# A change to a kernel

A Trainium2 kernel in raw Bass. Each change is traced through the code before it is run; then its result is given, and at the end why.

## The inputs

The reference program's inputs, by name, type and shape:

~~~text
x: float32 [8, 256, 256]
cond_2048: float32 [8, 512]
mask_BxSx1_fk1: float32 [8, 256, 1]
L0_cond_ln_g: float32 [256]
L0_cond_ln_b: float32 [256]
L0_cond_ada_w: float32 [768, 512]
L0_cond_ada_b: float32 [768]
L0_cond_in_proj_w: float32 [1024, 256]
L0_cond_conv_w: float32 [512, 4]
L0_cond_conv_b: float32 [512]
L0_cond_x_proj_w: float32 [96, 512]
L0_cond_dt_proj_w: float32 [512, 64]
L0_cond_dt_proj_b: float32 [512]
L0_cond_A_log: float32 [512, 16]
L0_cond_D_param: float32 [512]
L0_cond_out_proj_w: float32 [256, 512]
L1_cond_ln_w: float32 [256]
L1_cond_ln_b: float32 [256]
L1_cond_Wq: float32 [256, 256]
L1_cond_bq: float32 [256]
L1_cond_Wk: float32 [256, 256]
L1_cond_bk: float32 [256]
L1_cond_Wv: float32 [256, 256]
L1_cond_bv: float32 [256]
L1_cond_W_emb: float32 [512, 512]
L1_cond_b_emb: float32 [512]
L1_cond_ln2_w: float32 [256]
L1_cond_ln2_b: float32 [256]
L1_cond_W_out: float32 [256, 256]
L1_cond_b_out: float32 [256]
~~~

## The kernel

This version passes the check below. Parts that the changes do not touch are left out, as marked.

~~~python
from contextlib import ExitStack
import concourse.bass as bass
from concourse import mybir
F32 = mybir.dt.float32
BF16 = mybir.dt.bfloat16
ALU = mybir.AluOpType
ACT = mybir.ActivationFunctionType
AX = mybir.AxisListType
P = 128
NB, T, D, DI, N = 8, 256, 256, 512, 16
RANK, TAPS, HEADS = 64, 4, 8
DH = D // HEADS
KC = 512 // P
KD = D // P
DC = DI // P
TC = T // P
NQ = 4
UPC = N // NQ
U = DC * UPC
PAD = TAPS - 1
# ... lines 21 to 30 stand in the diff
NROWS = 4 * D + NB * T
COLS = {}
_at = 0
for _name, _n in (("A_log", DC * N), ("conv_w", DC * TAPS), ("conv_b", DC), ("D_par", DC), ("ln_g", KD),
                  ("ln_b", KD), ("ada_b", 2 * KD), ("emb_b", 2 * KD), ("ln1_w", KD), ("ln1_b", KD), ("ln2_w", KD),
                  ("ln2_b", KD), ("mask", NB * TC)):
# ... lines 37 to 56 stand in the diff
    return g - pool_units(g)
def build(nc, a, out):
    ctx = ExitStack()
    with ctx:
        def sb(name, shape):
            return ctx.enter_context(nc.sbuf_tensor(name, shape, F32))
# ... lines 63 to 66 left out
        def sem(name):
            return ctx.enter_context(nc.semaphore(name))
        par = sb("par", [P, NPAR])
        ident = sb("ident", [P, P])
        blockmask = sb("blockmask", [P, P])
        cT = sb("cT", [P, KC, NB])
        win = sb("win", [P, KD, 2 * DI])
        wxp = sb("wxp", [P, DC, RANK + 2 * N])
        wdt = sb("wdt", [ONES_ROW + 1, DI])
        wo = sb("wo", [P, DC, D])
        wqkvo = sb("wqkvo", [P, 4, KD, D])
        diagW = sb("diagW", [P, DC * TAPS, P])
        diagD = sb("diagD", [P, DC, P])
        ones3 = sbb("ones3", [SPLIT, T])
        rows3 = sbb("rows3", [SPLIT, NROWS])
        gb8, gate8 = sb("gb8", [NB, D]), sb("gate8", [NB, D])
        gate = sb("gate", [P, 2, D])
        mods = sb("mods", [P, 4 * KD, NB])
        m0s, m0b = sb("m0s", [P, KD, NB]), sb("m0b", [P, KD, NB])
        m1s, m1b = sb("m1s", [P, KD, NB]), sb("m1b", [P, KD, NB])
        Aneg = sb("Aneg", [P, DC * N])
        mhalf = sb("mhalf", [P, TC])
        xg = sb("xg", [P, XBUF, TC, D])
        st0, mv0 = sb("st0", [P, TC, 6]), sb("mv0", [P, TC, 2])
        ve0, rs0, nb0 = sb("ve0", [P, TC]), sb("rs0", [P, TC]), sb("nb0", [P, TC])
        xhat = sb("xhat", [P, TC, D])
        xnT = xhat
# ... lines 94 to 108 stand in the diff
        st1, mv1 = sb("st1", [P, TC, 6]), sb("mv1", [P, TC, 2])
        ve1, rs1, nb1 = sb("ve1", [P, TC]), sb("rs1", [P, TC]), sb("nb1", [P, TC])
        xh = sb("xh", [P, TC, D])
        xT = sb("xT", [P, KD, T])
        qmax, rq = sb("qmax", [P, TC, HEADS]), sb("rq", [P, TC, HEADS])
        qe = sb("qe", [P, TC, D])
        kmax, ksum, rk = sb("kmax", [P, KD]), sb("ksum", [P, KD]), sb("rk", [P, KD])
        ke = sb("ke", [P, KD, T])
        vm = sb("vm", [P, TC, D])
# ... lines 118 to 122 left out
        bc_dram = nc.dram_tensor("bc_rows", (2, 2 * N, T), F32, kind="Internal").ap()
        gate_dram = nc.dram_tensor("gate_rows", (NB, D), F32, kind="Internal").ap()
        ring = ps("ring", [P, 2, NQ, T])
        YT = ps("YT", [P, TC, P])
        PX = ps("PX", [P, 2, T])
# ... lines 128 to 135 stand in the diff
        s_ld_emb = sem("ld_emb")
        s_ld_win2 = sem("ld_win2")
        s_ld_win = sem("ld_win")
        s_ld_small = sem("ld_small")
        s_ld_w = sem("ld_w")
        s_ld_post = sem("ld_post")
# ... lines 142 to 148 left out
        s_emb_mm = sem("emb_mm")
        s_emb_ready = sem("emb_ready")
# ... lines 151 to 155 left out
        s_rows_ready = sem("rows_ready")
# ... lines 157 to 162 left out
        s_xz_mm = sem("xz_mm")
        s_xin_ready = sem("xin_ready")
        s_zraw_ready = sem("zraw_ready")
        s_conv_mm = sem("conv_mm")
        s_uraw_ready = sem("uraw_ready")
        s_u_ready = sem("u_ready")
# ... lines 169 to 175 stand in the diff
        s_vabs_ready = sem("vabs_ready")
        s_vexp_ready = sem("vexp_ready")
        s_vln_ready = sem("vln_ready")
# ... lines 179 to 188 stand in the diff
        s_hc_dve = sem("hc_dve")
        s_hc_pool = sem("hc_pool")
        s_y_acc = sem("y_acc")
        s_ygT_ready = sem("ygT_ready")
        s_yg_mm = sem("yg_mm")
# ... lines 194 to 212 left out
        s_qrec_ready = sem("qrec_ready")
# ... lines 214 to 222 left out
        s_att_ready = sem("att_ready")
# ... lines 224 to 230 left out
        s_hT_ready = sem("hT_ready")
        s_o_mm = sem("o_mm")
# ... lines 233 to 246 stand in the diff
            return bank.rearrange("p e t -> p (e t)")
        def over_batches(col):
            return col.unsqueeze(2).to_broadcast([P, col.shape[1], NB])
        block = ctx.enter_context(nc.Block())
        @block.sync
        def _(sp):
            def load_x(b):
                if b >= XBUF:
# ... lines 255 to 279 stand in the diff
                sp.dma_start(gate[:, b % 2, :], gate_dram[b].unsqueeze(0).to_broadcast([P, D])).then_inc(
                    gate_loaded[b % 2], 16)
            def store(b):
                sp.wait_ge(s_fin_ready, b + 1)
                sp.dma_start(out[b].rearrange("(c p) d -> p c d", p=P), x1[:, b % 2]).then_inc(s_out_stored, 16)
            def load_seg(tile, src, seg, n, sem):
                sp.dma_start(tile, src[:, seg:seg + n].rearrange("(k p) e -> p k e", p=P)).then_inc(sem, 16)
            sp.dma_start(cT[:, :, :], a["cT"].rearrange("(k p) b -> p k b", p=P)).then_inc(s_ld_par, 16)
            sp.dma_start(par[:, :], a["par"]).then_inc(s_ld_par, 16)
            load_x(0)
            load_seg(adaT[:, :, 0], a["ada_wT"], 0, D, s_ld_ada)
            load_seg(adaT[:, :, 1], a["ada_wT"], D, D, s_ld_ada)
            sp.dma_start(ident[:, :], a["ident"]).then_inc(s_ld_ident, 16)
            load_seg(win[:, :, 0:DI], a["in_wT"], 0, DI, s_ld_win)
            load_seg(win[:, :, DI:2 * DI], a["in_wT"], DI, DI, s_ld_win2)
            sp.wait_ge(s_pool_const, 3)
            for p in THIRDS:
                sp.dma_start(split_f[p:p + 1, :], a["rows"]).then_inc(s_ld_small, 16)
            sp.dma_start(wxp[:, :, :], a["xp_wT"].rearrange("(k p) e -> p k e", p=P)).then_inc(s_ld_w, 16)
            sp.dma_start(wdt[0:RANK, :], a["dt_wT"]).then_inc(s_ld_w, 16)
# ... lines 300 to 314 stand in the diff
            load_gate(0)
            load_gate(1)
            for b in range(1, NB + 3):
                if b < NB:
# ... lines 319 to 321 left out
                if b + 2 < NB:
                    load_x(b + 2)
                if b + 1 < NB and b >= 1:
                    load_gate(b + 1)
            sp.wait_ge(s_out_stored, 16 * NB)
        @block.gpsimd
        def _(pool):
            nc.gpsimd.memset(split_f, 0.0).then_inc(s_pool_const, 1)
            pool.wait_ge(s_pool_const, 1)
            nc.gpsimd.memset(wdt[RANK:ONES_ROW, :], 0.0).then_inc(s_pool_const, 1)
# ... lines 332 to 355 left out
            def rstd(ready, b, mv, ve, rs, nb, ve_sem, rs_sem, nbp_sem):
                pool.wait_ge(ready, 2 * TC * (b + 1))
                nc.gpsimd.tensor_scalar(ve[:, :], mv[:, :, 1], EPS, None, ALU.add).then_inc(ve_sem, 1)
# ... lines 359 to 361 left out
                nc.gpsimd.tensor_tensor(nb[:, :], mv[:, :, 0], rs[:, :], ALU.mult).then_inc(nbp_sem, 1)
                pool.wait_ge(nbp_sem, b + 1)
                nc.gpsimd.tensor_scalar(nb[:, :], nb[:, :], -1.0, None, ALU.mult).then_inc(rs_sem, 1)
            def rstd0(b):
# ... lines 366 to 368 left out
            def softplus_sum(b, h):
                pool.wait_ge(s_vln_ready, 2 * b + h + 1)
                half = slice(2 * h, 2 * h + 2)
                nc.gpsimd.tensor_tensor(dt[:, b % 2, half], dt[:, b % 2, half], vln[:, half], ALU.add).then_inc(
# ... lines 373 to 380 stand in the diff
                nc.gpsimd.memset(dt[:, b % 2, half, 0:1], BIG).then_inc(s_dt_ready, 1)
            def softplus_0(b):
# ... lines 383 to 410 stand in the diff
                nc.gpsimd.tensor_tensor(x1[:, b % 2], x1[:, b % 2], xg[:, b % XBUF], ALU.add).then_inc(s_x1_ready, 1)
            def rstd1(b):
# ... lines 413 to 415 left out
            def rstd2(b):
                if b >= 1:
# ... lines 418 to 431 stand in the diff
        @block.scalar
        def _(act):
            def setup():
                act.wait_ge(s_ld_par, 32)
                nc.scalar.activation(cT[:, :, :], cT[:, :, :], ACT.Silu).then_inc(s_sc_ready, 1)
                nc.scalar.activation(Aneg[:, :], pcol("A_log"), ACT.Exp).then_inc(s_aexp_ready, 1)
            def normalize(dst, src, rs, nb, ready):
                for c in range(TC):
                    nc.scalar.activation(dst[:, c, :], src[:, c, :], ACT.Identity, bias=nb[:, c:c + 1],
                                         scale=rs[:, c:c + 1]).then_inc(ready, 1)
            def normalize0(b):
                act.wait_ge(s_rs0_ready, 2 * b + 2)
                if b >= 1:
                    act.wait_ge(s_xz_mm, 4 * b)
                normalize(xhat, xg[:, b % XBUF], rs0, nb0, s_xhat_ready)
            def modulated(b):
# ... lines 448 to 450 left out
                for k in range(KD):
                    nc.scalar.activation(xnT[:, k, :], PX[:, k, :], ACT.Identity, bias=m0b[:, k, b:b + 1],
                                         scale=m0s[:, k, b:b + 1]).then_inc(s_xn_ready, 1)
            def copy_x(b, h):
                act.wait_ge(s_xz_mm, 4 * b + h + 1)
# ... lines 456 to 459 left out
                nc.scalar.activation(vln[:, 2 * h:2 * h + 2, :], xz_bank(b, h)[:, :, :], ACT.Copy).then_inc(s_xin_ready, 1)
            def copy_u(b, h):
                act.wait_ge(s_conv_mm, 2 * b + h + 1)
                if b >= 2:
                    act.wait_ge(s_y_acc, U * (b - 2) + U - UPC + 1)
                for e in range(2):
                    dc = 2 * h + e
# ... lines 467 to 494 stand in the diff
                if b >= 2:
                    act.wait_ge(s_da_ready, U * (b - 1))
                    act.wait_ge(s_dt_ready, 2 * (b - 1))
                nc.scalar.activation(dt[:, b % 2, half], PX[:, :, :], ACT.Relu).then_inc(s_vpos_ready, 1)
                act.wait_ge(s_conv_mm, 2 * b + 2)
                nc.scalar.activation(vln[:, half], PX[:, :, :], ACT.Abs).then_inc(s_vabs_ready, 1)
                act.wait_ge(s_vabs_ready, 2 * b + h + 1)
# ... lines 502 to 535 stand in the diff
                if b >= 1:
                    act.wait_ge(s_out_mm, b)
                nc.scalar.activation(yg[:, 2 * h:2 * h + 2, :], PY[:, :, :], ACT.Copy).then_inc(s_yg_ready, 1)
            def normalize1(b):
# ... lines 540 to 543 left out
            def normalize2(b):
# ... lines 545 to 547 left out
            def norm1(b):
# ... lines 549 to 573 left out
            def silu_h(b):
                act.wait_ge(s_yT_mm, b + 1)
                act.wait_ge(s_emb_ready, 1 + 3 * KD)
                for k in range(KD):
                    nc.scalar.activation(xT[:, k, :], PZ[:, k, :], ACT.Silu, bias=m1b[:, k, b:b + 1],
                                         scale=m1s[:, k, b:b + 1]).then_inc(s_hT_ready, 1)
            def copy_x_0(b):
                copy_x(b, 0)
            def copy_x_1(b):
                copy_x(b, 1)
            def copy_yg_0(b):
                copy_yg(b, 0)
            def copy_yg_1(b):
                copy_yg(b, 1)
            def copy_u_0(b):
                copy_u(b, 0)
            def copy_u_1(b):
                copy_u(b, 1)
            def softplus_parts_0(b):
# ... lines 593 to 602 stand in the diff
                    silu_z(b)
                if b >= 3:
                    silu_h(b - 3)
# ... lines 606 to 623 stand in the diff
            def stats(b, src, st, mv, ready):
                for c in range(TC):
                    V.bn_stats(st[:, c, :], src[:, c, :]).then_inc(ready, 1)
                for c in range(TC):
                    dve.wait_ge(ready, 2 * TC * b + TC)
                    V.bn_aggr(mv[:, c, :], st[:, c, :]).then_inc(ready, 1)
            def stats0(b):
                dve.wait_ge(x_loaded[b % XBUF], 16 * (b // XBUF + 1))
                if b >= 1:
                    dve.wait_ge(s_ve0_ready, b)
                    dve.wait_ge(s_rs0_ready, 2 * b)
                stats(b, xg[:, b % XBUF], st0, mv0, s_st0_ready)
# ... lines 636 to 661 stand in the diff
                dve.wait_ge(s_out_mm, b + 1)
                dve.wait_ge(gate_loaded[b % 2], 16 * (b // 2 + 1))
                if b >= 2:
                    dve.wait_ge(s_out_stored, 16 * (b - 1))
                V.tensor_tensor(x1[:, b % 2], PY[:, :, :], gate[:, b % 2, :].unsqueeze(1).to_broadcast([P, TC, D]),
                                ALU.mult).then_inc(s_gated, 1)
            def stats1(b):
# ... lines 669 to 672 left out
            def max_qk(b):
                dve.wait_ge(s_q_mm, b + 1)
                heads = PY[:, :, :].rearrange("p c (h e) -> p (c h) e", h=HEADS)
                V.tensor_reduce(qmax[:, :, :].rearrange("p c h -> p (c h)"), heads, AX.X,
                                ALU.max).then_inc(s_qmax_ready, 1)
                dve.wait_ge(s_k_mm, b + 1)
                V.tensor_reduce(kmax[:, :], PZ[:, :, :], AX.X, ALU.max, negate=True).then_inc(s_kmax_ready, 1)
# ... lines 680 to 723 left out
            def setup_rows():
# ... lines 725 to 739 left out
                V.tensor_copy(rows3[low:SPLIT, :], split_f[low:SPLIT]).then_inc(s_rows_ready, 1)
                dve.wait_ge(s_rows_ready, 1)
            def setup_gate8():
                dve.wait_ge(s_emb_mm, 1)
                dve.wait_ge(s_ld_emb, 64)
                V.tensor_tensor(gate8[:, :], PY[0:NB, 0, :], gb8[:, :], ALU.add).then_inc(s_gate8_ready, 1)
            def add_emb_bias():
                dve.wait_ge(s_emb_mm, 2)
                pm = PZ[:, 0, 0:2 * KD * NB].rearrange("p (j b) -> p j b", b=NB)
                V.tensor_tensor(mods[:, 2 * KD:4 * KD, :], pm, over_batches(pcol("emb_b")),
                                ALU.add).then_inc(s_emb_ready, 1)
                dve.wait_ge(s_emb_ready, 1)
                for k in range(KD):
                    for dst, w in ((m1s, "ln2_w"), (m1b, "ln2_b")):
                        V.tensor_scalar(dst[:, k, :], mods[:, 2 * KD + k, :], 1.0, pcol(w, k, k + 1), ALU.add,
                                        ALU.mult).then_inc(s_emb_ready, 1)
                dve.wait_ge(s_emb_ready, 1 + 2 * KD)
# ... lines 757 to 770 stand in the diff
                if g == -21:
# ... lines 772 to 780 stand in the diff
            M = nc.tensor.matmul
            def transposes(dst, src):
                for k in range(2):
                    for c in range(2):
                        ins = nc.tensor.transpose(dst[:, k, P * c:P * c + P], src[:, c, P * k:P * k + P], ident[:, :])
                return ins
            def setup_mods(pm, w, lo):
                for j in range(2 * KD):
                    for k in range(KC):
                        ins = M(pm[:, j, :], w[:, k, lo + j // KD, P * (j % KD):P * (j % KD) + P], cT[:, k, :],
                                start=(k == 0), stop=(k == KC - 1))
                return ins
            def setup_ada():
                pe.wait_ge(s_sc_ready, 1)
                pe.wait_ge(s_ld_ada, 32)
                pm = PX[:, 0, 0:2 * KD * NB].rearrange("p (j b) -> p j b", b=NB)
# ... lines 797 to 806 stand in the diff
            def transpose_x(b):
                pe.wait_ge(s_xhat_ready, TC * (b + 1))
                if b == 0:
# ... lines 810 to 816 stand in the diff
                    pe.wait_ge(s_xn_ready, KD * (b + 1))
                if b == 0:
                    if h == 0:
                        pe.wait_ge(s_ld_win, 16)
                    if h == 2:
                        pe.wait_ge(s_ld_win2, 16)
# ... lines 823 to 831 stand in the diff
                        for k in range(KD):
                            ins = M(xz_bank(b, h)[:, e, :], win[:, k, lo:lo + P], xnT[:, k, :], start=(k == 0),
                                    stop=(k == KD - 1))
                else:
                    c = h - 2
                    for k in range(KD):
                        ins = M(flat(xz_bank(b, h)), xnT[:, k, P * c:P * c + P], win[:, k, DI:2 * DI], start=(k == 0),
                                stop=(k == KD - 1))
                ins.then_inc(s_xz_mm, 1)
            def convolve(b, h):
# ... lines 842 to 845 left out
                elif b >= 1 and h == 0:
                    pe.wait_ge(s_xin_ready, 2 * b + 2)
                elif b >= 1:
                    pe.wait_ge(s_uraw_ready, 2 * b + 1)
                for e in range(2):
                    dc = 2 * h + e
                    dst = conv_bank(b, h)[:, e, :]
                    for s in range(TAPS):
                        ins = M(dst, diagW[:, TAPS * dc + s, :], conv[:, dc, s:s + T], start=(s == 0), stop=(s == TAPS - 1))
# ... lines 855 to 908 stand in the diff
                    if DC * b + dc >= 1:
                        pe.wait_ge(s_ygT_ready, DC * b + dc)
                    for c in range(TC):
                        M(YT[:, c, :], u[:, b % 2, dc, P * c:P * c + P], diagD[:, dc, :], start=(c == 0), stop=False,
                          skip_group_check=True)
                if by_pool(g):
                    pe.wait_ge(s_hc_pool, pool_units(g + 1))
                else:
                    pe.wait_ge(s_hc_dve, dve_units(g + 1))
                for j in range(NQ):
                    for c in range(TC):
                        ins = M(YT[:, c, :], hs[:, g % HBUF, j, P * c:P * c + P], ident[:, :], is_transpose=True,
                                start=False, stop=(q == UPC - 1 and j == NQ - 1 and c == TC - 1), skip_group_check=True)
                ins.then_inc(s_y_acc, 1)
            def transpose_yg(b, h):
                pe.wait_ge(s_ygT_ready, DC * b + 2 * h + 2)
                if b == 0 and h == 0:
                    pe.wait_ge(s_gate8_ready, 1)
                elif h == 0:
                    pe.wait_ge(s_yq_ready, b)
                else:
                    pe.wait_ge(s_yg_ready, 2 * b + 1)
                for e in range(2):
                    for c in range(TC):
                        lo = P * (2 * h + e)
                        ins = nc.tensor.transpose(PY[:, e, P * c:P * c + P], zs[:, b % 2, c, lo:lo + P], ident[:, :])
                ins.then_inc(s_yg_mm, 1)
            def out_proj(b):
                if b == 0:
                    pe.wait_ge(s_ld_post, 16 * 6)
                    pe.wait_ge(s_rows_ready, 1)
                pe.wait_ge(s_yg_ready, 2 * (b + 1))
                for c in range(TC):
                    for k in range(DC):
                        ins = M(PY[:, c, :], yg[:, k, P * c:P * c + P], wo[:, k, :], start=(k == 0),
                                stop=(k == DC - 1))
                ins.then_inc(s_out_mm, 1)
            def transpose_x1(b):
                pe.wait_ge(s_xh_ready, TC * (b + 1))
                if b == 0:
                    pe.wait_ge(s_emb_ready, 1)
                else:
                    pe.wait_ge(s_hT_ready, KD * b)
                transposes(PZ, xh).then_inc(s_x1T_mm, 1)
            def rows(dst, w):
# ... lines 954 to 981 left out
            def k_times_v(b):
                pe.wait_ge(s_kT_ready, b + 1)
                pe.wait_ge(s_qT_ready, b + 1)
                for c in range(TC):
                    for h in range(KD):
                        lo = HEADS * c + HEADS // KD * h
                        M(PZ[:, 1, lo:lo + HEADS // KD], qT[:, h, P * c:P * c + P], blockmask[:, 0::DH], start=True,
                          stop=True)
                for h in range(KD):
                    for c in range(TC):
                        ins = M(PZ[:, 0, P * h:P * h + P], kT[:, c, P * h:P * h + P], vm[:, c, P * h:P * h + P],
                                start=(c == 0), stop=(c == TC - 1))
                ins.then_inc(s_att_mm, 1)
            def q_times_att(b):
                pe.wait_ge(s_att_ready, KD * (b + 1))
                for c in range(TC):
                    for h in range(KD):
                        ins = M(PY[:, c, P * h:P * h + P], qT[:, h, P * c:P * c + P], att[:, h, :], start=True,
                                stop=True)
# ... lines 1001 to 1006 stand in the diff
                pe.wait_ge(s_gated, min(b + 2, NB))
                rows(PY, 3).then_inc(s_o_mm, 1)
# ... lines 1009 to 1012 left out
            def in_proj_2(b):
                in_proj(b, 2)
            def in_proj_3(b):
# ... lines 1016 to 1018 left out
            def convolve_1(b):
                convolve(b, 1)
            def dt_proj_0(b):
# ... lines 1022 to 1051 stand in the diff
           L0_cond_D_param, L0_cond_out_proj_w, L1_cond_ln_w, L1_cond_ln_b, L1_cond_Wq, L1_cond_bq, L1_cond_Wk,
           L1_cond_bk, L1_cond_Wv, L1_cond_bv, L1_cond_W_emb, L1_cond_b_emb, L1_cond_ln2_w, L1_cond_ln2_b,
           L1_cond_W_out, L1_cond_b_out):
# ... lines 1055 to 1061 left out
    par = np.concatenate([
        cols(L0_cond_A_log), cols(L0_cond_conv_w), cols(L0_cond_conv_b), cols(L0_cond_D_param),
        cols(L0_cond_ln_g), cols(L0_cond_ln_b), cols(np.asarray(L0_cond_ada_b)[:2 * D]), cols(L1_cond_b_emb),
# ... lines 1065 to 1084 left out
~~~

## The check

Each version is built for the chip and then run in the instruction-level simulator with its race detector on. The run must end, and the outputs must be finite and agree with the reference within bounds. A version can fail by a data race, a semaphore race, a deadlock, NaN or inf, wrong values, a read of memory that it has not written, or a refusal by the build. The simulator fills memory that was never written with NaN and refuses most reads of bytes that still belong to an earlier tile.

## Change 1, to the kernel above

~~~diff
--- before.py
+++ after.py
@@ -21,10 +21,8 @@
 EPS = 1e-5
 BIG = 1e37
 MASKED = 1e6
-XBUF, HBUF, ABUF = 3, 5, 1
-LAG = 2
-PE_QUARTERS = (3,)
-BEHIND = 2
+XBUF, HBUF = 3, 10
+LAG, BEHIND = 2, 3
 THIRDS = (0, 64, 96)
 SPLIT = THIRDS[-1] + 1
 ONES_ROW = RANK + 2 * N
@@ -37,20 +35,12 @@
     COLS[_name] = (_at, _at + _n)
     _at += _n
 NPAR = _at
-FIRST, LAST = -24, NB * U + 27
+FIRST, LAST = -24, NB * U + 28
 def due(g, slot):
     b, at = divmod(g - slot, U)
     return b if at == 0 and 0 <= b < NB else None
-def by_pe(g):
-    return g % UPC in PE_QUARTERS
 def by_pool(g):
-    return by_pe(g)
-def pe_driven(g):
-    return sum(by_pe(i) for i in range(g))
-def pool_driven(g):
-    return g - pe_driven(g)
-def pe_unit(k):
-    return [g for g in range(NB * U) if by_pe(g)][k]
+    return g % U in (1, 9, 13)
 def pool_units(g):
     return sum(by_pool(i) for i in range(g))
 def dve_units(g):
@@ -94,15 +84,10 @@
         u = sb("u", [P, 2, DC, T])
         zs = sb("zs", [P, 2, TC, DI])
         xdbl = sb("xdbl", [ONES_ROW + 1, T])
-        BT = sb("BT", [P, 2, TC, NQ])
         conv = sb("conv", [P, DC, PAD + T])
         vln = conv[:, :, PAD:]
         dt, dtu = sb("dt", [P, 2, DC, T]), sb("dtu", [P, 2, DC, T])
-        dtuT = sb("dtuT", [P, 2, TC, DI])
-        diagB = sb("diagB", [P, 2, TC, NQ, P])
-        Br = sb("Br", [P, 2, N - NQ * len(PE_QUARTERS), T])
-        Cr = sb("Cr", [P, 2, N, T])
-        da = sb("da", [P, ABUF, NQ, T])
+        Br, Cr = sb("Br", [P, N, T]), sb("Cr", [P, N, T])
         hs = sb("hs", [P, HBUF, NQ, T])
         yg = sb("yg", [P, DC, T])
         x1 = sb("x1", [P, 2, TC, D])
@@ -128,8 +113,9 @@
         PY = ps("PY", [P, 2, T])
         PZ = ps("PZ", [P, 2, T])
         split_f = hs[0:SPLIT, 0:3].rearrange("p s n t -> p (s n t)")
-        adaT = Cr[:, 1, 0:3 * KC, :].rearrange("p (k s) e -> p k s e", k=KC)
-        embT = Br[:, 1, 0:2 * KC, :].rearrange("p (k s) e -> p k s e", k=KC)
+        adaT = hs[:, 5:7].rearrange("p s n t -> p (s n t)").rearrange("p (k s e) -> p k s e", k=KC, s=2)
+        gateT = wo
+        embT = wqkvo[:, :, :, :].rearrange("p w k e -> p (w k e)").rearrange("p (k s e) -> p k s e", k=KC, s=2)
         s_ld_par = sem("ld_par")
         s_ld_ident = sem("ld_ident")
         s_ld_ada = sem("ld_ada")
@@ -169,7 +155,6 @@
         s_z_ready = sem("z_ready")
         s_xp_mm = sem("xp_mm")
         s_xdbl_ready = sem("xdbl_ready")
-        s_BT_ready = sem("BT_ready")
         s_bc_stored = sem("bc_stored")
         s_dt_mm = sem("dt_mm")
         s_vpos_ready = sem("vpos_ready")
@@ -179,10 +164,6 @@
         s_dt_sum = sem("dt_sum")
         s_dtu_ready = sem("dtu_ready")
         s_dt_ready = sem("dt_ready")
-        s_dtuT_mm = sem("dtuT_mm")
-        s_dtuT_ready = sem("dtuT_ready")
-        s_diagB_ready = sem("diagB_ready")
-        s_dbu_mm = sem("dbu_mm")
         s_dbu_pool = sem("dbu_pool")
         s_da_ready = sem("da_ready")
         s_scan_done = sem("scan_done")
@@ -233,14 +214,13 @@
         s_fin_ready = sem("fin_ready")
         x_loaded = [sem(f"x_loaded{i}") for i in range(XBUF)]
         gate_loaded = [sem(f"gate_loaded{i}") for i in range(2)]
-        b_loaded = [[sem(f"b_loaded{i}_{q}") for q in range(UPC - len(PE_QUARTERS))] for i in range(2)]
-        c_loaded = [[sem(f"c_loaded{i}_{q}") for q in range(UPC)] for i in range(2)]
+        b_loaded, c_loaded = [sem(f"b_loaded{q}") for q in range(UPC)], [sem(f"c_loaded{q}") for q in range(UPC)]
         s_out_stored = sem("out_stored")
         def pcol(name, lo=0, hi=None):
             s, e = COLS[name]
             return par[:, s + lo:(e if hi is None else s + hi)]
         def xz_bank(b, h):
-            return (PX, PY, PZ, ring[:, 1, 0:2, :])[h] if b == 0 else PX
+            return (PX, PY, PZ, ring[:, 1, 0:2, :])[h] if b == 0 else (PX, PX, PZ, PZ)[h]
         def conv_bank(b, h):
             return (PX, PY)[h] if b == 0 else PX
         def flat(bank):
@@ -255,25 +235,33 @@
                     sp.wait_ge(s_x1_ready, b - XBUF + 1)
                 sp.dma_start(xg[:, b % XBUF], a["x"][b].rearrange("(c p) d -> p c d", p=P)).then_inc(
                     x_loaded[b % XBUF], 16)
+            def broadcast_b(b, q):
+                if b >= 1:
+                    sp.wait_ge(s_dbu_pool, U * b - UPC + q + 1)
+                sp.dma_start(Br[:, NQ * q:NQ * q + NQ],
+                             bc_dram[b % 2, NQ * q:NQ * q + NQ].unsqueeze(0).to_broadcast([P, NQ, T])).then_inc(b_loaded[q], 16)
+            def broadcast_c(b, q):
+                if b >= 1:
+                    last = U * b - UPC + q
+                    if by_pool(last):
+                        sp.wait_ge(s_hc_pool, pool_units(last + 1))
+                    else:
+                        sp.wait_ge(s_hc_dve, dve_units(last + 1))
+                sp.dma_start(Cr[:, NQ * q:NQ * q + NQ],
+                             bc_dram[b % 2, N + NQ * q:N + NQ * q + NQ].unsqueeze(0).to_broadcast([P, NQ, T])).then_inc(
+                                 c_loaded[q], 16)
             def broadcast_bc(b):
-                if b >= 2:
-                    sp.wait_ge(s_dbu_pool, pool_driven(U * (b - 1)))
-                    sp.wait_ge(s_hc_dve, dve_units(U * (b - 1)))
-                    sp.wait_ge(s_hc_pool, pool_units(U * (b - 1)))
-                if b == 1:
-                    sp.wait_ge(s_emb_mm, 2)
                 sp.wait_ge(s_xdbl_ready, b + 1)
                 sp.dma_start(bc_dram[b % 2], xdbl[RANK:RANK + 2 * N, :]).then_inc(s_bc_stored, 16)
                 sp.wait_ge(s_bc_stored, 16 * (b + 1))
-                for q in range(UPC):
-                    states = slice(NQ * q, NQ * q + NQ)
-                    if q not in PE_QUARTERS:
-                        sp.dma_start(Br[:, b % 2, states],
-                                     bc_dram[b % 2, states].unsqueeze(0).to_broadcast([P, NQ, T])).then_inc(
-                                         b_loaded[b % 2][q], 16)
-                    sp.dma_start(Cr[:, b % 2, states],
-                                 bc_dram[b % 2, N + NQ * q:N + NQ * q + NQ].unsqueeze(0).to_broadcast([P, NQ, T])).then_inc(
-                                     c_loaded[b % 2][q], 16)
+                broadcast_b(b, 0)
+                broadcast_b(b, 1)
+                broadcast_c(b, 0)
+                broadcast_b(b, 2)
+                broadcast_c(b, 1)
+                broadcast_b(b, 3)
+                broadcast_c(b, 2)
+                broadcast_c(b, 3)
             def load_gate(b):
                 if b >= 2:
                     sp.wait_ge(s_gated, b - 1)
@@ -300,15 +288,16 @@
             sp.dma_start(wdt[ONES_ROW:ONES_ROW + 1, :], a["dt_b"].unsqueeze(0)).then_inc(s_ld_w, 16)
             load_x(1)
             sp.dma_start(gb8[:, :], a["ada_b"][2 * D:3 * D].unsqueeze(0).to_broadcast([NB, D])).then_inc(s_ld_emb, 16)
-            load_seg(adaT[:, :, 2], a["ada_wT"], 2 * D, D, s_ld_emb)
+            load_seg(gateT[:, :, :], a["ada_wT"], 2 * D, D, s_ld_emb)
             load_seg(embT[:, :, 0], a["W_emb"], 0, D, s_ld_emb)
             load_seg(embT[:, :, 1], a["W_emb"], D, D, s_ld_emb)
             broadcast_bc(0)
+            load_x(2)
+            sp.dma_start(blockmask[:, :], a["blockmask"]).then_inc(s_ld_post, 16)
+            sp.wait_ge(s_emb_mm, 2)
             sp.dma_start(wo[:, :, :], a["out_wT"].rearrange("(k p) e -> p k e", p=P)).then_inc(s_ld_post, 16)
             for i, w in enumerate(("Wq", "Wk", "Wv", "W_out")):
                 sp.dma_start(wqkvo[:, i], a[w].rearrange("(k p) e -> p k e", p=P)).then_inc(s_ld_post, 16)
-            sp.dma_start(blockmask[:, :], a["blockmask"]).then_inc(s_ld_post, 16)
-            load_x(2)
             sp.wait_ge(s_gate8_ready, 1)
             sp.dma_start(gate_dram, gate8[:, :]).then_inc(s_gate_stored, 16)
             sp.wait_ge(s_gate_stored, 16)
@@ -373,8 +362,7 @@
                     s_dt_sum, 1)
                 pool.wait_ge(s_dt_sum, 2 * b + h + 1)
                 if b >= 2:
-                    pool.wait_ge(s_dbu_pool, pool_driven(U * (b - 1)))
-                    pool.wait_ge(s_dtuT_mm, 2 * (b - 1))
+                    pool.wait_ge(s_dbu_pool, U * (b - 1))
                 nc.gpsimd.tensor_tensor(dtu[:, b % 2, half], dt[:, b % 2, half], u[:, b % 2, half],
                                         ALU.mult).then_inc(s_dtu_ready, 1)
                 pool.wait_ge(s_dtu_ready, 2 * b + h + 1)
@@ -383,28 +371,23 @@
                 softplus_sum(b, 0)
             def softplus_1(b):
                 softplus_sum(b, 1)
-            def diagonals(b):
-                pool.wait_ge(s_BT_ready, b + 1)
-                if b >= 2:
-                    pool.wait_ge(s_dbu_mm, pe_driven(U * (b - 1)))
-                nc.gpsimd.tensor_tensor(
-                    diagB[:, b % 2], ident[:, :].unsqueeze(1).unsqueeze(1).to_broadcast([P, TC, NQ, P]),
-                    BT[:, b % 2].unsqueeze(3).to_broadcast([P, TC, NQ, P]), ALU.mult).then_inc(s_diagB_ready, 1)
             def inputs_of(b, i):
                 g, dc, q = U * b + i, i // UPC, i % UPC
+                if g == 0:
+                    pool.wait_ge(s_rows_ready, 1)
                 if dc == 0:
-                    pool.wait_ge(b_loaded[b % 2][q], 16 * (b // 2 + 1))
+                    pool.wait_ge(b_loaded[q], 16 * (b + 1))
                 if g >= HBUF:
                     pool.wait_ge(s_y_acc, g - HBUF + 1)
                 nc.gpsimd.tensor_tensor(
                     hs[:, g % HBUF], dtu[:, b % 2, dc, :].unsqueeze(1).to_broadcast([P, NQ, T]),
-                    Br[:, b % 2, NQ * q:NQ * q + NQ, :], ALU.mult).then_inc(s_dbu_pool, 1)
+                    Br[:, NQ * q:NQ * q + NQ, :], ALU.mult).then_inc(s_dbu_pool, 1)
             def states_times_c(b, i):
                 g, q = U * b + i, i % UPC
                 pool.wait_ge(s_scan_done, g + 1)
                 if i < UPC:
-                    pool.wait_ge(c_loaded[b % 2][q], 16 * (b // 2 + 1))
-                nc.gpsimd.tensor_tensor(hs[:, g % HBUF], hs[:, g % HBUF], Cr[:, b % 2, NQ * q:NQ * q + NQ, :],
+                    pool.wait_ge(c_loaded[q], 16 * (b + 1))
+                nc.gpsimd.tensor_tensor(hs[:, g % HBUF], hs[:, g % HBUF], Cr[:, NQ * q:NQ * q + NQ, :],
                                         ALU.mult).then_inc(s_hc_pool, 1)
             def residual(b):
                 pool.wait_ge(s_gated, b + 1)
@@ -418,14 +401,14 @@
                     pool.wait_ge(s_yh_ready, TC * b)
                 rstd(s_st2_ready, b, mv2, ve2, rs2, nb2, s_ve2_ready, s_rs2_ready, s_nbp2)
             for g in range(FIRST, LAST):
-                if 0 <= g < NB * U and not by_pe(g):
+                if 0 <= g < NB * U:
                     inputs_of(g // U, g % U)
                 if 0 <= g - BEHIND < NB * U and by_pool(g - BEHIND):
                     states_times_c((g - BEHIND) // U, (g - BEHIND) % U)
                 if g == -20:
                     setup_diags()
-                for slot, step in ((-21, rstd0), (-7, softplus_0), (-5, softplus_1), (-4, diagonals),
-                                   (21, residual), (23, rstd1), (33, rstd2)):
+                for slot, step in ((-21, rstd0), (-4, softplus_0), (-3, softplus_1), (23, residual), (25, rstd1),
+                                   (36, rstd2)):
                     b = due(g, slot)
                     if b is not None:
                         step(b)
@@ -467,28 +450,22 @@
                     ins = nc.scalar.activation(u[:, b % 2, dc, :], conv_bank(b, h)[:, e, :], ACT.Identity,
                                                bias=pcol("conv_b", dc, dc + 1))
                 ins.then_inc(s_uraw_ready, 1)
-            def copy_z(b):
-                act.wait_ge(s_xz_mm, 4 * b + 3)
+            def copy_z(b, c):
+                act.wait_ge(s_xz_mm, 4 * b + 3 + c)
                 if b >= 2:
                     act.wait_ge(s_yg_mm, 2 * (b - 1))
-                nc.scalar.activation(zs[:, b % 2, 0, :], flat(xz_bank(b, 2)), ACT.Copy).then_inc(s_zraw_ready, 1)
-            def silu_z(b):
-                act.wait_ge(s_xz_mm, 4 * b + 4)
-                nc.scalar.activation(zs[:, b % 2, 1, :], flat(xz_bank(b, 3)), ACT.Silu).then_inc(s_z_ready, 1)
-                act.wait_ge(s_zraw_ready, b + 1)
-                nc.scalar.activation(zs[:, b % 2, 0, :], zs[:, b % 2, 0, :], ACT.Silu).then_inc(s_z_ready, 1)
+                nc.scalar.activation(zs[:, b % 2, c, :], flat(xz_bank(b, 2 + c)), ACT.Copy).then_inc(s_zraw_ready, 1)
             def silu_u(b):
                 act.wait_ge(s_uraw_ready, 2 * b + 2)
                 nc.scalar.activation(u[:, b % 2], u[:, b % 2], ACT.Silu).then_inc(s_u_ready, 1)
+            def silu_z(b):
+                act.wait_ge(s_zraw_ready, 2 * b + 2)
+                nc.scalar.activation(zs[:, b % 2], zs[:, b % 2], ACT.Silu).then_inc(s_z_ready, 1)
             def copy_xdbl(b):
                 act.wait_ge(s_xp_mm, b + 1)
                 if b >= 1:
                     act.wait_ge(s_bc_stored, 16 * b)
                 nc.scalar.activation(xdbl[0:ONES_ROW, :], PX[0:ONES_ROW, 0, :], ACT.Copy).then_inc(s_xdbl_ready, 1)
-                if b >= 2:
-                    act.wait_ge(s_diagB_ready, b - 1)
-                nc.scalar.activation(BT[:, b % 2].rearrange("p c n -> p (c n)"), PX[:, 1, 0:TC * NQ],
-                                     ACT.Copy).then_inc(s_BT_ready, 1)
             def softplus_parts(b, h):
                 half = slice(2 * h, 2 * h + 2)
                 act.wait_ge(s_dt_mm, 2 * b + h + 1)
@@ -502,34 +479,19 @@
                 nc.scalar.activation(vln[:, half], vln[:, half], ACT.Exp, scale=-1.0).then_inc(s_vexp_ready, 1)
                 act.wait_ge(s_vexp_ready, 2 * b + h + 1)
                 nc.scalar.activation(vln[:, half], vln[:, half], ACT.Ln, bias=1.0).then_inc(s_vln_ready, 1)
-            def copy_dtuT(b, h):
-                act.wait_ge(s_dtuT_mm, 2 * b + h + 1)
-                if b >= 2:
-                    act.wait_ge(s_dbu_mm, pe_driven(U * (b - 1)))
-                nc.scalar.activation(dtuT[:, b % 2, :, 2 * P * h:2 * P * h + 2 * P], PX[:, :, :],
-                                     ACT.Copy).then_inc(s_dtuT_ready, 1)
             def decays(b, i):
                 g, dc, q = U * b + i, i // UPC, i % UPC
                 if i % (U // 2) == 0:
                     act.wait_ge(s_dt_ready, 2 * b + i // (U // 2) + 1)
                 if g == 0:
                     act.wait_ge(s_aneg_ready, 1)
-                if by_pe(g):
-                    k = pe_driven(g)
-                    dst = da[:, k % ABUF]
-                    if k >= ABUF:
-                        act.wait_ge(s_scan_done, pe_unit(k - ABUF) + 1)
-                else:
-                    dst = ring[:, g % 2]
-                    if g >= 2 and by_pool(g - 2):
-                        act.wait_ge(s_scan_done, g - 1)
-                    elif g >= 2:
-                        act.wait_ge(s_hc_dve, dve_units(g - 1))
-                    else:
-                        act.wait_ge(s_z_ready, 2)
+                if g >= 2 and by_pool(g - 2):
+                    act.wait_ge(s_scan_done, g - 1)
+                elif g >= 2:
+                    act.wait_ge(s_hc_dve, dve_units(g - 1))
                 for j in range(NQ):
                     c = N * dc + NQ * q + j
-                    ins = nc.scalar.activation(dst[:, j, :], dt[:, b % 2, dc, :], ACT.Exp, scale=Aneg[:, c:c + 1])
+                    ins = nc.scalar.activation(ring[:, g % 2, j, :], dt[:, b % 2, dc, :], ACT.Exp, scale=Aneg[:, c:c + 1])
                 ins.then_inc(s_da_ready, 1)
             def copy_yg(b, h):
                 act.wait_ge(s_yg_mm, 2 * b + h + 1)
@@ -593,10 +555,10 @@
                 softplus_parts(b, 0)
             def softplus_parts_1(b):
                 softplus_parts(b, 1)
-            def copy_dtuT_0(b):
-                copy_dtuT(b, 0)
-            def copy_dtuT_1(b):
-                copy_dtuT(b, 1)
+            def copy_z_0(b):
+                copy_z(b, 0)
+            def copy_z_1(b):
+                copy_z(b, 1)
             def silus(b):
                 if b < NB:
                     silu_u(b)
@@ -606,18 +568,18 @@
                 nc.scalar.preload_act_table_set("natural_log_exp_and_others")
             setup()
             for g in range(FIRST, LAST):
-                if 0 <= g < NB * U:
-                    decays(g // U, g % U)
-                for slot, step in ((-18, normalize0), (-17, modulated), (-16, copy_x_0), (-15, copy_x_1),
-                                   (-14, copy_u_0), (-13, copy_u_1), (-11, copy_z), (-7, copy_xdbl),
-                                   (-6, softplus_parts_0), (-5, softplus_parts_1), (-3, copy_dtuT_0), (-2, copy_dtuT_1),
-                                   (18, copy_yg_0), (19, copy_yg_1), (25, normalize1), (26, norm1), (29, exp_qk),
-                                   (30, mask_v), (31, copy_qT), (32, copy_kT), (36, normalize2)):
+                for slot, step in ((-18, normalize0), (-18, modulated), (-17, copy_x_0), (-16, copy_x_1), (-15, copy_u_0),
+                                   (-14, copy_u_1), (-13, copy_z_0), (-12, copy_z_1), (-8, copy_xdbl),
+                                   (-7, softplus_parts_0), (-6, softplus_parts_1),
+                                   (20, copy_yg_0), (21, copy_yg_1), (26, normalize1), (27, norm1), (29, exp_qk),
+                                   (30, mask_v), (31, copy_qT), (32, copy_kT), (37, normalize2)):
                     b = due(g, slot)
                     if b is not None:
                         step(b)
                 if (g + 9) % U == 0 and 0 <= (g + 9) // U < NB + 3:
                     silus((g + 9) // U)
+                if 0 <= g < NB * U:
+                    decays(g // U, g % U)
         @block.vector
         def _(dve):
             V = nc.vector
@@ -636,26 +598,19 @@
             def scan_unit(b, i):
                 g, q = U * b + i, i % UPC
                 dve.wait_ge(s_da_ready, g + 1)
-                if by_pe(g):
-                    k = pe_driven(g)
-                    dve.wait_ge(s_dbu_mm, k + 1)
-                    if g >= HBUF:
-                        dve.wait_ge(s_y_acc, g - HBUF + 1)
-                    decays, driven = flat(da[:, k % ABUF]), flat(ring[:, g % 2])
-                else:
-                    dve.wait_ge(s_dbu_pool, pool_driven(g + 1))
-                    decays, driven = flat(ring[:, g % 2]), flat(hs[:, g % HBUF])
-                states = flat(hs[:, g % HBUF]) if by_pool(g) else flat(ring[:, g % 2])
-                V.tensor_tensor_scan(states, decays, driven, 0.0, ALU.mult, ALU.add).then_inc(s_scan_done, 1)
-                if not by_pool(g):
-                    dve.wait_ge(s_scan_done, g + 1)
-                    if i < UPC:
-                        dve.wait_ge(c_loaded[b % 2][q], 16 * (b // 2 + 1))
-                    V.tensor_tensor(hs[:, g % HBUF], ring[:, g % 2], Cr[:, b % 2, NQ * q:NQ * q + NQ, :],
-                                    ALU.mult).then_inc(s_hc_dve, 1)
+                dve.wait_ge(s_dbu_pool, g + 1)
+                decays, driven = flat(ring[:, g % 2]), flat(hs[:, g % HBUF])
+                V.tensor_tensor_scan(driven if by_pool(g) else decays, decays, driven, 0.0, ALU.mult, ALU.add).then_inc(
+                    s_scan_done, 1)
+            def states_times_c(b, i):
+                g, q = U * b + i, i % UPC
+                dve.wait_ge(s_scan_done, g + 1)
+                if i < UPC:
+                    dve.wait_ge(c_loaded[q], 16 * (b + 1))
+                V.tensor_tensor(hs[:, g % HBUF], ring[:, g % 2], Cr[:, NQ * q:NQ * q + NQ, :], ALU.mult).then_inc(s_hc_dve, 1)
             def gate_y(b, dc):
                 dve.wait_ge(s_y_acc, U * b + UPC * (dc + 1))
-                dve.wait_ge(s_z_ready, 2 * b + 2)
+                dve.wait_ge(s_z_ready, b + 1)
                 z = zs[:, b % 2, :, P * dc:P * dc + P]
                 V.tensor_tensor(z, YT[:, :, :], z, ALU.mult).then_inc(s_ygT_ready, 1)
             def gate_x(b):
@@ -757,14 +712,16 @@
                 for k in range(KD):
                     V.tensor_tensor(m1b[:, k, :], m1b[:, k, :], mods[:, 3 * KD + k, :], ALU.add).then_inc(s_emb_ready, 1)
             for g in range(FIRST, LAST):
+                if 0 <= g < NB * U:
+                    scan_unit(g // U, g % U)
                 for dc in range(DC):
-                    b = due(g, UPC * dc + UPC + LAG)
+                    b = due(g, UPC * dc + UPC + LAG - 1)
                     if b is not None:
                         gate_y(b, dc)
-                if 0 <= g < NB * U:
-                    scan_unit(g // U, g % U)
-                for slot, step in ((-22, stats0), (21, gate_x), (22, stats1), (27, max_qk), (29, sum_k),
-                                   (31, head_blocks), (32, normalize_q), (33, stats2), (40, finish)):
+                if 0 <= g < NB * U and not by_pool(g):
+                    states_times_c(g // U, g % U)
+                for slot, step in ((-22, stats0), (23, gate_x), (24, stats1), (28, max_qk), (30, sum_k),
+                                   (33, head_blocks), (34, normalize_q), (35, stats2), (42, finish)):
                     b = due(g, slot)
                     if b is not None:
                         step(b)
@@ -772,9 +729,8 @@
                     setup_mods()
                 if g == -15:
                     setup_rows()
-                if g == 2:
+                if g == 8:
                     setup_gate8()
-                if g == 4:
                     add_emb_bias()
         @block.tensor
         def _(pe):
@@ -797,10 +753,10 @@
                 setup_mods(pm, adaT, 0).then_inc(s_mod_mm, 1)
             def setup_emb():
                 pe.wait_ge(s_ld_emb, 64)
-                pe.wait_ge(s_zraw_ready, 1)
+                pe.wait_ge(s_zraw_ready, 4)
                 pe.wait_ge(s_uraw_ready, 2)
                 for k in range(KC):
-                    ins = M(PY[0:NB, 0, :], cT[:, k, :], adaT[:, k, 2], start=(k == 0), stop=(k == KC - 1))
+                    ins = M(PY[0:NB, 0, :], cT[:, k, :], gateT[:, k, :], start=(k == 0), stop=(k == KC - 1))
                 ins.then_inc(s_emb_mm, 1)
                 pm = PZ[:, 0, 0:2 * KD * NB].rearrange("p (j b) -> p j b", b=NB)
                 setup_mods(pm, embT, 0).then_inc(s_emb_mm, 1)
@@ -810,7 +766,7 @@
                     pe.wait_ge(s_ld_ident, 16)
                     pe.wait_ge(s_mod_ready, 1)
                 if b >= 1:
-                    pe.wait_ge(s_dtuT_ready, 2 * b)
+                    pe.wait_ge(s_vabs_ready, 2 * b)
                 transposes(PX, xhat).then_inc(s_xT_mm, 1)
             def in_proj(b, h):
                 if h == 0:
@@ -823,9 +779,12 @@
                 elif h == 1:
                     pe.wait_ge(s_xin_ready, 2 * b + 1)
                 elif h == 2:
-                    pe.wait_ge(s_uraw_ready, 2 * b + 2)
+                    pe.wait_ge(s_emb_ready, 1)
+                    if b >= 3:
+                        pe.wait_ge(s_att_ready, KD * (b - 2))
+                        pe.wait_ge(s_qrec_ready, b - 2)
                 elif h == 3:
-                    pe.wait_ge(s_zraw_ready, b + 1)
+                    pe.wait_ge(s_zraw_ready, 2 * b + 1)
                 if h < 2:
                     for e in range(2):
                         lo = P * (2 * h + e)
@@ -855,54 +814,20 @@
                 ins.then_inc(s_conv_mm, 1)
             def x_proj(b):
                 pe.wait_ge(s_u_ready, b + 1)
-                if b >= 1:
-                    pe.wait_ge(s_z_ready, 2 * b + 1)
                 if b == 0:
                     pe.wait_ge(s_ld_w, 48)
                 for k in range(DC):
-                    M(PX[0:RANK + 2 * N, 0, :], wxp[:, k, :], u[:, b % 2, k, :], start=(k == 0), stop=(k == DC - 1))
-                for c in range(TC):
-                    for k in range(DC):
-                        ins = M(PX[:, 1, NQ * c:NQ * c + NQ], u[:, b % 2, k, P * c:P * c + P],
-                                wxp[:, k, RANK + NQ * PE_QUARTERS[0]:RANK + NQ * PE_QUARTERS[0] + NQ],
-                                start=(k == 0), stop=(k == DC - 1))
+                    ins = M(PX[0:RANK + 2 * N, 0, :], wxp[:, k, :], u[:, b % 2, k, :], start=(k == 0), stop=(k == DC - 1))
                 ins.then_inc(s_xp_mm, 1)
             def dt_proj(b, h):
                 if h == 0:
                     pe.wait_ge(s_xdbl_ready, b + 1)
-                    pe.wait_ge(s_BT_ready, b + 1)
                 else:
                     pe.wait_ge(s_vabs_ready, 2 * b + 1)
                 for e in range(2):
                     lo = P * (2 * h + e)
                     ins = M(PX[:, e, :], wdt[:, lo:lo + P], xdbl[:, :], start=True, stop=True)
                 ins.then_inc(s_dt_mm, 1)
-            def transpose_dtu(b, h):
-                pe.wait_ge(s_dtu_ready, 2 * b + h + 1)
-                if h == 0:
-                    pe.wait_ge(s_vabs_ready, 2 * b + 2)
-                else:
-                    pe.wait_ge(s_dtuT_ready, 2 * b + 1)
-                for c in range(TC):
-                    for e in range(2):
-                        ins = nc.tensor.transpose(PX[:, c, P * e:P * e + P], dtu[:, b % 2, 2 * h + e, P * c:P * c + P],
-                                                  ident[:, :])
-                ins.then_inc(s_dtuT_mm, 1)
-            def drive(b, i):
-                g, dc = U * b + i, i // UPC
-                if i % (U // 2) == UPC - 1:
-                    pe.wait_ge(s_dtuT_ready, 2 * b + i // (U // 2) + 1)
-                if dc == 0:
-                    pe.wait_ge(s_diagB_ready, b + 1)
-                if by_pool(g - 2):
-                    pe.wait_ge(s_scan_done, g - 1)
-                else:
-                    pe.wait_ge(s_hc_dve, dve_units(g - 1))
-                for c in range(TC):
-                    for j in range(0, NQ, 2):
-                        ins = M(ring[:, g % 2, j:j + 2, P * c:P * c + P], dtuT[:, b % 2, c, P * dc:P * dc + P],
-                                diagB[:, b % 2, c, j:j + 2, :], start=True, stop=True, skip_group_check=True)
-                ins.then_inc(s_dbu_mm, 1)
             def sum_states(b, i):
                 g, dc, q = U * b + i, i // UPC, i % UPC
                 if q == 0:
@@ -1001,6 +926,8 @@
                 ins.then_inc(s_y_mm, 1)
             def transpose_y(b):
                 pe.wait_ge(s_yh_ready, TC * (b + 1))
+                if b + 3 < NB:
+                    pe.wait_ge(s_zraw_ready, 2 * b + 8)
                 transposes(PZ, xh).then_inc(s_yT_mm, 1)
             def output(b):
                 pe.wait_ge(s_hT_ready, KD * (b + 1))
@@ -1022,30 +949,23 @@
                 dt_proj(b, 0)
             def dt_proj_1(b):
                 dt_proj(b, 1)
-            def transpose_dtu_0(b):
-                transpose_dtu(b, 0)
-            def transpose_dtu_1(b):
-                transpose_dtu(b, 1)
             def transpose_yg_0(b):
                 transpose_yg(b, 0)
             def transpose_yg_1(b):
                 transpose_yg(b, 1)
             setup_ada()
             for g in range(FIRST, LAST):
-                if 0 <= g + 1 < NB * U and by_pe(g + 1):
-                    drive((g + 1) // U, (g + 1) % U)
                 if 0 <= g - LAG < NB * U:
                     sum_states((g - LAG) // U, (g - LAG) % U)
                 for slot, step in ((-19, transpose_x), (-18, in_proj_0), (-17, in_proj_1), (-16, convolve_0),
-                                   (-15, convolve_1), (-13, in_proj_2), (-12, in_proj_3), (-10, x_proj), (-9, dt_proj_0),
-                                   (-8, dt_proj_1), (-6, transpose_dtu_0), (-4, transpose_dtu_1),
-                                   (17, transpose_yg_0), (18, transpose_yg_1), (20, out_proj), (25, transpose_x1),
-                                   (26, q_and_k), (27, v_rows), (29, transpose_qk), (30, k_times_v), (31, q_times_att),
-                                   (35, transpose_y), (38, output)):
+                                   (-15, convolve_1), (-14, in_proj_2), (-13, in_proj_3), (-9, x_proj), (-8, dt_proj_0),
+                                   (-7, dt_proj_1), (20, transpose_yg_0), (21, transpose_yg_1), (22, out_proj),
+                                   (26, transpose_x1), (27, q_and_k), (28, v_rows), (30, transpose_qk), (31, k_times_v),
+                                   (33, q_times_att), (37, transpose_y), (39, output)):
                     b = due(g, slot)
                     if b is not None:
                         step(b)
-                if g == 0:
+                if g == 6:
                     setup_emb()
 def kernel(x, cond_2048, mask_BxSx1_fk1, L0_cond_ln_g, L0_cond_ln_b, L0_cond_ada_w, L0_cond_ada_b, L0_cond_in_proj_w,
            L0_cond_conv_w, L0_cond_conv_b, L0_cond_x_proj_w, L0_cond_dt_proj_w, L0_cond_dt_proj_b, L0_cond_A_log,
~~~

### Trace

1. Hunks in order.
   - Constants: XBUF 3, HBUF 5→10, ABUF and PE_QUARTERS dropped, BEHIND 2→3; LAST +1; `by_pool` becomes `g % U in (1, 9, 13)`.
   - Buffers: BT, dtuT, diagB and da removed; Br and Cr single-buffered; hs doubled.
   - Aliases: adaT onto hs slots 5 and 6, gateT onto wo, embT onto wqkvo.
   - Semaphores: BT, dtuT, diagB and dbu_mm removed; b_loaded and c_loaded now one per quarter.
   - `xz_bank` for b>=1 becomes (PX, PX, PZ, PZ).
   - SP: per-quarter broadcasts with waits; the wo and wqkvo loads move behind `sp.wait_ge(s_emb_mm, 2)`.
   - Pool: every unit's inputs, new slots, wait on s_rows_ready.
   - ACT: `copy_z(b, c)` twice a batch, `silu_z` one instruction, decays always into ring and last in the loop.
   - DVE: scan split from states_times_c, slots moved, gate8 and emb bias at g == 8.
   - PE: setup_emb at g == 6 with zraw 4, in_proj h == 2 waits changed, transpose_dtu and drive removed, slots moved.

2. Space and shapes. The removed BT, dtuT, diagB and da, half of Cr and a third of Br outweigh the 20 KiB that hs gains per partition (5 slots × 4 × 256 × 4 B), so space shrinks.

3. hs aliases. split_f lies in slots 0 to 2 and adaT in slots 5 and 6, so they are disjoint. Does Pool's unit 0 overwrite split_f too soon? `if g == 0: pool.wait_ge(s_rows_ready, 1)` follows the copy out of split_f. Unit 5 overwrites adaT: Pool has waited on s_vln_ready, whose chain starts at transpose_x(0), which sits behind setup_ada on PE and behind s_mod_ready. Closed.

4. Cr without a direct wait. Unit 5 on DVE has q = 1 and i = 5, so it skips the `c_loaded[q]` wait, and unit 1, the one that waits, is on Pool. Can DVE read Cr quarter 1 before it lands? Pool runs states_times_c(1) at g = 4 (BEHIND = 3), with the wait on `c_loaded[1]`, before inputs_of(5) at g = 5. scan_unit(5) needs `s_dbu_pool` >= 6, which is inputs_of(5), so DVE is behind Pool's passed wait. The same distance holds in every batch. Closed.

5. Refilling Br and Cr. For b = 1, `broadcast_b` waits dbu_pool 13, 14, 15, 16. `broadcast_c` uses last = 12, 13, 14, 15: unit 13 is Pool's (hc_pool 3), the others DVE's. inputs_of(19) needs quarter 3, which SP issues after hc_pool 3; Pool does that at g = 16, before g = 19. No circle here. The per-quarter semaphores have one DMA in flight each, because the next waits for a consumer of the previous.

6. Ring and scan. For a Pool unit the scan writes onto `driven` in hs, index for index; only the decays come from PSUM, so one PSUM tensor input, which the Trainium skill allows for VectorE. Decays of g wait for scan or hc of g-2. The dropped z_ready wait for g < 2: copy_z_1(0) reads ring slot 1 on ACT, and silu_z(0) at g = -9 waits zraw 2 on the same engine before decays(1). Closed.

7. Semaphore counts for z. copy_z increments s_zraw_ready twice per batch: batch 0 gives 2 and batch 1 gives 4. setup_emb waits `s_zraw_ready, 4`, so it needs both z copies of batch 1, hence in_proj(1, 2) and in_proj(1, 3) must have run on PE. Their slots -14 and -13 put b = 1 at g = 2 and g = 3, and setup_emb comes at g = 6. On that count alone the order is consistent.

8. The wait inside in_proj for h == 2. The chain is `if b == 0:` … `elif h == 1:` … `elif h == 2: pe.wait_ge(s_emb_ready, 1)`. It is not narrowed to later batches; only the two waits below it stand under `if b >= 3`. So at PE's g = 2 trip, due(2, -14) is divmod(16, 16) = (1, 0), and in_proj(1, 2) executes `pe.wait_ge(s_emb_ready, 1)`. Who raises s_emb_ready to 1? The printed increments are all in add_emb_bias. Its first is on the `mods` add, followed by `dve.wait_ge(s_emb_ready, 1)`, and its later targets, 1 + 2·KD and then 1 + 3·KD in silu_h, count from zero with that add as the first. So no earlier increment fits.

9. What add_emb_bias needs. DVE calls it at g == 8 and it begins with `dve.wait_ge(s_emb_mm, 2)`. The two s_emb_mm increments are both in setup_emb, called on PE by `if g == 6: setup_emb()`. That stands behind g = 2 in PE's own program, so PE waits at g = 2 for an increment that only its own g = 6 work can release.

10. Could the wait be satisfied another way? For b = 0 the first arm is taken, so PE passes g = -14 without it. The batch 1 call is unconditional in the loop and runs before g = 6 on every schedule, since a queue's wait holds what follows it. Even placed first, setup_emb would be held: it needs zraw 4, which needs in_proj(1, 2) and in_proj(1, 3). So there are two closed cycles between the same pair. The omitted lines 1016 to 1018 and 1009 to 1012 hold wrappers and residue of neighbouring definitions; `def in_proj_2(b): in_proj(b, 2)` is printed.

11. What the other engines do then. PE at g = 2 has already run sum_states(0), as that precedes the slots. ACT goes on to copy_z_0(1) at g = 3 and waits s_xz_mm 4·1+3 = 7, never reached since in_proj(1, 2) would be the increment to 7. DVE stops for lack of da_ready. Pool runs ahead to inputs_of(10), needing y_acc 1, and soon stops at a scan_done that does not come. SP waits in `s_emb_mm, 2` after blockmask. All five are parked.

12. Anything earlier? Before PE's g = 2: PX passes from softplus to transpose_x(1) at g = -3 with `s_vabs_ready, 2·b` = 2, after the Abs that is the last reader in batch 0. x_proj(0) lost its BT half and z_ready wait; for b = 0 that wait never applied. dt_proj(0) still waits xdbl_ready and vabs. setup_mods and PZ in batch 0 precede in order. No race or unwritten read appears in that prefix.

13. Weighing. Cr quarter 1, the adaT overlay and the in-place scan all close. The cycle in steps 8 to 10 is certain on every schedule and is met in the first batch's units, before any output is stored. The forecast is a hang: PE blocked at in_proj(1, 2) on s_emb_ready, which setup_emb on the same queue must first make possible.

Verdict before the run: it deadlocks (chance of passing: 3 in 100).

### Result

The version deadlocked.

~~~text
DeadlockException: Deadlock detected!
simulate(): machine quiescent with 53 timeline(s) still parked — deadlock:
  core 0 I-1051: parked on SemWait { wait: SyncWait { sync_type: semaphore, id: 130, ant_name: Some("xz_mm"), wait_mode: sem_ge_imm, wait_value: Some(7), wait_reg: None }, receive_overhead_ns: 8 }
  core 0 I-2387: parked on SemWait { wait: SyncWait { sync_type: semaphore, id: 149, ant_name: Some("da_ready"), wait_mode: sem_ge_imm, wait_value: Some(4), wait_reg: None }, receive_overhead_ns: 11 }
  core 0 I-343: parked on SemWait { wait: SyncWait { sync_type: semaphore, id: 153, ant_name: Some("y_acc"), wait_mode: sem_ge_imm, wait_value: Some(2), wait_reg: None }, receive_overhead_ns: 35 }
[cut]
~~~

## Trying a fix

Steps 8 to 11 found it: the parked "xz_mm" 7 is copy_z_0(1), behind in_proj(1, 2) on s_emb_ready. From batch 2, in_proj_3 similarly waits for copy_z_0, which needs s_yg_mm from later transpose_yg calls. The message is cut.

~~~diff
--- before.py
+++ after.py
@@ -570,5 +570,5 @@
             for g in range(FIRST, LAST):
                 for slot, step in ((-18, normalize0), (-18, modulated), (-17, copy_x_0), (-16, copy_x_1), (-15, copy_u_0),
-                                   (-14, copy_u_1), (-13, copy_z_0), (-12, copy_z_1), (-8, copy_xdbl),
+                                   (-14, copy_u_1), (-11, copy_z_0), (-10, copy_z_1), (-8, copy_xdbl),
                                    (-7, softplus_parts_0), (-6, softplus_parts_1),
                                    (20, copy_yg_0), (21, copy_yg_1), (26, normalize1), (27, norm1), (29, exp_qk),
@@ -780,5 +780,6 @@
                     pe.wait_ge(s_xin_ready, 2 * b + 1)
                 elif h == 2:
-                    pe.wait_ge(s_emb_ready, 1)
+                    if b >= 2:
+                        pe.wait_ge(s_emb_ready, 1)
                     if b >= 3:
                         pe.wait_ge(s_att_ready, KD * (b - 2))
@@ -959,8 +960,8 @@
                     sum_states((g - LAG) // U, (g - LAG) % U)
                 for slot, step in ((-19, transpose_x), (-18, in_proj_0), (-17, in_proj_1), (-16, convolve_0),
-                                   (-15, convolve_1), (-14, in_proj_2), (-13, in_proj_3), (-9, x_proj), (-8, dt_proj_0),
+                                   (-15, convolve_1), (-14, in_proj_2), (-10, in_proj_3), (-9, x_proj), (-8, dt_proj_0),
                                    (-7, dt_proj_1), (20, transpose_yg_0), (21, transpose_yg_1), (22, out_proj),
                                    (26, transpose_x1), (27, q_and_k), (28, v_rows), (30, transpose_qk), (31, k_times_v),
-                                   (33, q_times_att), (37, transpose_y), (39, output)):
+                                   (33, q_times_att), (38, transpose_y), (39, output)):
                     b = due(g, slot)
                     if b is not None:
~~~

Batch 1 reuses PZ after s_xdbl_ready, behind silu_z's wait for both old z copies. For batch 2, copy_yg_0 at 20 and transpose_yg_1 at 21 now precede what needs them: copy_z_0 at 21, in_proj_3 at 22. transpose_y moves to 38, behind in_proj_3, since it waits for both z copies. PZ keeps its guards and space is unchanged. Left-out waits or another hidden cycle remain the risk. Chance of passing: 77 in 100.

The patched version passed the check.

The run confirms that the patched version ends with correct outputs and without races; it was not run on a chip. The patch cures the fault: `in_proj` awaits `s_emb_ready` only from batch 2, and the order of reuse stays guarded. It gives up the change's early slots for `in_proj_3`, both z copies and `transpose_y`. The wait edit and the slot moves passed together, so neither is proven alone.

## Why change 1 failed

The rule that decides the case is the code's: an engine executes its waits in program order, so no wait may depend on work placed later on its own queue. A chip would hang too; the Trainium skill's page on debugging hangs lists unsatisfiable semaphore waits as a cause. The passing kernel ran `setup_emb` at g == 0 with zraw 1, and its `in_proj` did not wait on emb_ready.

The second ring, read from the code and not shown by a run of its own, has the same rule across two queues: a wait that guards the reuse of a buffer hangs when the last read of that buffer needs, directly or through other queues, work placed behind the wait. Before the change `transpose_yg` stood at 17 and 18 and `copy_yg` at 18 and 19. `in_proj_3` fell at 20 and `copy_z` at 21 for the batch two later. The change moved the first group later and the second earlier, so they crossed.

The trace in hindsight. The forecast of the trace was right, and steps 8 and 9 decided it.

Step 11 is false where Pool "soon stops at a scan_done that does not come": unit 9's `states_times_c` falls at g = 12, and Pool already parks at g = 11, in `inputs_of` for unit 11, on y_acc 2.

Step 10 guesses at left-out lines with "hold wrappers and residue"; nothing rests on it.

The trace missed a later deadlock, which no run showed alone. At g = 19 PE's `in_proj(2, 3)` waits zraw 5, from `copy_z_0(2)`, which waits yg_mm 2; PE issues that only at g = 20 and 21. The patched version places that copy at g = 21 and the projection at g = 22.

To carry over. When a change adds a wait inside a step that several batches call, or moves a one-time setup or a step's slot in an engine's loop, place each wait and its increment at their loop trips and check that no engine waits on its own later work, directly or through another engine.
